# Two transformer layers with top-32 and multi-query attention and mixture-of-experts feed-forwards

A Trainium2 kernel in raw Bass, and a series of changes to it. Each change is traced through the code, then its result is given.

The kernel is built from blocks of phases A, M, B and E, and each block gives every engine its own instruction stream. A phase-A block spends five rounds on the 34 feed-forward tiles of layer 0 and three rounds on 16 attention pairs of layer 0; eight pairs of one layer-1 sequence, `cur`, are woven through the rounds of phases A, M and B. PE computes scores, transposes and products in PSUM, ACT evaluates exponentials and empties banks, DVE searches for the largest scores, and Pool applies gates and masks and forms the low parts of layer-1 projections. Short jobs share the one bank `MI` in the order of the list `uses`, handed over by `mi_full` and `mi_free`. All ordering between engines is by semaphores counted from zero in a block, and `clear_semaphores` zeroes them in a barrier of all engines.

## The inputs

The reference program's inputs, by name, type and shape:

~~~text
L0_attn_x: float32 [16, 256, 128]
L0_attn_Wq: float32 [128, 128]
L0_attn_Wk: float32 [8, 128]
L0_attn_Wv: float32 [8, 128]
L0_ffn_sW1: float32 [1, 128, 512]
L0_ffn_sb1: float32 [1, 512]
L0_ffn_sW2: float32 [1, 512, 128]
L0_ffn_sb2: float32 [1, 128]
L0_ffn_rW1: float32 [15, 128, 256]
L0_ffn_rb1: float32 [15, 256]
L0_ffn_rW2: float32 [15, 256, 128]
L0_ffn_rb2: float32 [15, 128]
L0_ffn_gW: float32 [128, 15]
L0_ffn_gb: float32 [15]
L1_attn_Wq: float32 [128, 128]
L1_attn_bq: float32 [128]
L1_attn_Wk: float32 [128, 128]
L1_attn_bk: float32 [128]
L1_attn_Wv: float32 [128, 128]
L1_attn_bv: float32 [128]
L1_attn_Wo: float32 [128, 128]
L1_attn_bo: float32 [128]
L1_ffn_router_w: float32 [8, 128]
L1_ffn_gate_w: float32 [8, 512, 128]
L1_ffn_up_w: float32 [8, 512, 128]
L1_ffn_down_w: float32 [8, 128, 512]
~~~

## The kernel

This version passes the check below. Parts that the changes do not touch are left out, as marked.

~~~python
from contextlib import ExitStack
import numpy as np
import concourse.bass as bass
from concourse import mybir
F32 = mybir.dt.float32
F32R = mybir.dt.float32r
BF16 = mybir.dt.bfloat16
ALU = mybir.AluOpType
ACT = mybir.ActivationFunctionType
AX_X = mybir.AxisListType.X
P = 128
D = 128
NSEQ, SEQ = 16, 256
NTOK = NSEQ * SEQ
NT = NTOK // P
CH = 512
CT = CH // P
NCH = NTOK // CH
NH, DH = 16, 8
NG, HG = 4, 4
SCALE = float(DH) ** -0.5
TOPK = 32
F_SH, F_R, NE0 = 512, 256, 15
T_SH = F_SH // P
TILES0 = (F_SH + NE0 * F_R) // P
NE1, F1 = 8, 512
TILES1 = NE1 * F1 // P
PER_E1 = F1 // P
EPS = 1e-5
MASKED = -1.0e30
TAKEN = -2.0e30
IS_TAKEN = -1.5e30
NEVER = -3.0e38
ROUNDS = 8
W1C = 3 * P
W0 = 2 * SEQ
R_HI, R_LO_Q, R_LO_K, R_MAX = 0, DH, 2 * DH, 3 * DH
F_ROUNDS = 5
LEAD = 4
def build(nc, A, out):
    GD = nc.dram_tensor("gates_t", (16, NTOK), F32, kind="Internal").ap()
    MD = nc.dram_tensor("masks_t", (NE1, NTOK), F32, kind="Internal").ap()
    with ExitStack() as ctx:
        def sb(name, shape, dt=F32, c=ctx):
            return c.enter_context(nc.sbuf_tensor(name, shape, dt))
        ps = ctx.enter_context(nc.psum_tensor("ps", [P, 8, 512], F32))
        B_H0, B_H1, B_ACC, B_MI, B_S, B_PT, B_O = 0, 1, 2, 3, 4, 6, 7
        S1 = ps[:, B_S:B_S + 2, :]
        PT = ps[:, B_PT, :]
        OB = [ps[:, B_O, 0:SEQ], ps[:, B_O, SEQ:2 * SEQ]]
        MI = ps[:, B_MI, :]
        ACC = ps[:, B_ACC, :]
# ... lines 53 to 90 left out
        def sem(name):
            sems[name] = ctx.enter_context(nc.semaphore(name))
            return sems[name]
# ... lines 94 to 155 left out
        consts = sem("consts")
        numbers = sorted(s.num for s in sems.values())
        assert numbers == list(range(numbers[0], numbers[0] + len(numbers)))
        def clear_semaphores():
            nc.multi_engine_barrier(list(nc.engines.keys()),
                                    sems_to_clear=range(numbers[0], numbers[-1] + 1))
        clear_semaphores()
        def pair_heads(n):
            j, gp = n // 2, n % 2
            return j, (2 * gp, 2 * gp + 1)
        tiles1 = [(g, c, w) for g in range(2) for c, w in ((0, P), (P, 2 * P))]
        L0_PAIRS = 2 * ROUNDS
        def block(i, phase, cur=False, prev=None, nxt=None, tail=None):
            is_a, is_b, is_m = phase == "A", phase == "B", phase == "M"
            prev_is, nxt_is = prev is not None, nxt is not None
            tok0 = i * CH
            chunk = xT[:, bass.ds(tok0, CH)]
            has_tail = tail is not None
            own_tail = has_tail and is_a and not cur
            if is_a:
                def shares(n, of):
                    return [-(-n * (m + 1) // of) + (-n * m // of) for m in range(of)]
                n_steps = shares(TILES0, F_ROUNDS) + shares(L0_PAIRS, ROUNDS - F_ROUNDS)
                is_f = [r < F_ROUNDS for r in range(ROUNDS)]
            else:
                n_steps = [4] * ROUNDS
                is_f = [False] * ROUNDS
            n_rounds = 0 if phase == "E" else ROUNDS
            def steps_of(r):
                base = sum(n_steps[(F_ROUNDS if is_a and r >= F_ROUNDS else 0):r])
                return list(enumerate(range(base, base + n_steps[r])))
            order = [(1, -1)] if prev_is else []
            for r in range(n_rounds):
                if is_a and not is_f[r]:
                    for k, u in steps_of(r):
                        order += [(0, u - 1)] if u else []
                        order += [(1, r - 1)] if k == 1 and cur else []
                    if r == ROUNDS - 1:
                        order += [(0, L0_PAIRS - 1)]
                elif cur and r:
                    order += [(1, r - 1)]
            turn_order = [q for q in order if q[0] == 1]
            def odd_before(pair):
                return sum(1 for q in order[:order.index(pair)] if q[1] % 2 == 1)
            slots = []
            if is_a:
                for u in range(-LEAD, L0_PAIRS):
                    if u + LEAD < L0_PAIRS:
                        slots += [("M", 2 * (u + LEAD)), ("M", 2 * (u + LEAD) + 1)]
                    if u >= 0:
                        slots += [("X", 2 * u), ("X", 2 * u + 1)]
            placed = {}
            def place(r, names, steps=range(ROUNDS)):
                for k, name in zip(steps, names):
                    placed[r, k] = name
            of_prev = ("o1_0", "o1_1", "att1", "y1")
            of_cur = ("qk1_1", "qk1_2", "qk1_3", "v1")
            in_tail = ("o0_0", "o0_1", "o0_2", "o0_3", "ln", "logits", "masks")
            if is_a:
                if cur:
                    place(0, of_cur, (3, 4, 5, 6))
                if prev_is:
                    place(1, of_prev, (3, 4, 5, 6))
                if has_tail and cur:
                    place(0, in_tail[0:2], (1, 2))
                    place(1, in_tail[2:4], (0, 1))
                    place(2, in_tail[4:6], (3, 4))
                    place(3, in_tail[6:7], (0,))
                place(2, ("q0_0", "q0_1"), (5, 6))
                place(3, ("q0_2", "q0_3", "k0", "v0"), (3, 4, 5, 6))
            elif not is_b or cur or prev_is:
                if cur:
                    place(0, of_cur)
                if prev_is:
                    place(1, of_prev)
                if has_tail:
                    place(2, in_tail[0:4])
                    place(3, in_tail[4:6], (1, 2))
                    place(4, in_tail[6:7])
            uses = [placed[k] for k in sorted(placed)]
            if is_a:
                uses += ["ffn"] + [f"m_{v}" for v in range(L0_PAIRS // 2)]
                if own_tail:
                    uses += list(in_tail)
                uses += ["qkn"] if nxt_is else []
            else:
                if is_m:
                    uses += ["total"]
                uses += ["qkn"] if nxt_is else []
                if is_b:
                    uses += ["ffn"]
            std_at, exp_at = ((2, 2), (3, 2)) if is_a else ((3, 0), (4, 0))
            outputs = [name for name in uses if name[:2] in ("o0", "o1")]
            projections = [name for name in uses if name[:2] in ("qk", "q0", "k0")]
            of_layer1 = [name for name in projections if name[:2] == "qk"]
            of_layer0 = [name for name in projections if name[:2] != "qk"]
            def parts_free(act, name):
                n = projections.index(name)
                if n:
                    before = projections[n - 1]
                    if before in of_layer1:
                        act.wait_ge(split1, 2 * of_layer1.index(before) + 2)
                    else:
                        act.wait_ge(split0, of_layer0.index(before) + 1)
            def bank_mine(pe, name):
                if uses.index(name):
                    pe.wait_ge(mi_free, uses.index(name))
            def bank_full(eng, name):
                eng.wait_ge(mi_full, uses.index(name) + 1)
            with nc.Block(no_gpsimd_drain=True) as blk:
                @blk.sync
# ... lines 267 to 295 left out
                def _(pe):
# ... lines 297 to 342 left out
                    def scores1(n):
                        if cur:
                            pe.wait_ge(exp1_done, n)
                        if n % 2 == 0:
                            pe.wait_ge(split1, 2 * of_layer1.index(
                                "qkn" if n == ROUNDS else f"qk1_{n // 2}") + 2)
                        j, groups = pair_heads(n % ROUNDS)
                        for b in range(2):
                            o = S1[:, b, 0:W1C].rearrange("p (a k) -> p a k", k=P)[:, 0:3:2, :]
                            nc.tensor.matmul(o, ident16[:, :],
                                             causal16[:, :].unsqueeze(1).broadcast_to([P, 2, P]),
                                             start=True, stop=True)
                        for c0, w, q0 in ((0, P, 0), (P, 2 * P, P)):
                            for b, g in enumerate(groups):
                                last = nc.tensor.matmul(S1[:, b, c0:c0 + w],
                                                        q1[32 * g:32 * g + 32, j, q0:q0 + P],
                                                        k1[32 * g:32 * g + 32, j, 0:w],
                                                        start=False, stop=True, skip_group_check=True)
                        last.then_inc(scored1, 1)
                    def score_bank(kind, h):
                        k = slots.index((kind, h))
                        if k < 3:
# ... lines 365 to 368 left out
                            else:
                                pe.wait_ge(act_done, TILES0 - 1 + k)
                        else:
                            kind, h = slots[k - 3]
# ... lines 373 to 410 left out
                    def values(pair):
                        layer, n = pair
                        j, groups = pair_heads(n % ROUNDS)
                        if odd_before(pair):
                            pe.wait_ge(o_taken, odd_before(pair))
                        if layer == 1:
                            k = turn_order.index(pair)
                            pe.wait_ge(pts_ready, 2 * k + 2)
                            if n == 0:
                                pe.wait_ge(v1_ready, 1)
                        else:
                            if n == 0:
                                pe.wait_ge(v0_ready, 1)
                            pe.wait_ge(exp0_done, 2 * n + 2)
                        for kt in range(2):
                            for b, g in enumerate(groups):
                                o = OB[layer][32 * g:32 * g + 32, :]
                                if layer == 1:
                                    h = HG * g + j
                                    p = pts[:, k % 2, b, :]
                                    if kt == 0:
                                        last = nc.tensor.matmul(o, vx1[:, 0, h, :], p[:, 0:SEQ],
                                                                start=True, stop=True)
                                    else:
                                        last = nc.tensor.matmul(o[:, P:SEQ], vx1[:, 1, h, :], p[:, SEQ:W1C],
                                                                start=False, stop=True, skip_group_check=True)
                                else:
                                    last = nc.tensor.matmul(o, mqa.vx[:, n // ROUNDS, kt, :],
                                                            mqa.e[:, n % 2, b, kt * SEQ:(kt + 1) * SEQ],
                                                            start=(kt == 0), stop=(kt == 1))
                        last.then_inc(pv_done, 1)
                    def tiles_turned(src):
                        for t in range(CT):
                            last = nc.tensor.transpose(MI[:, t * P:(t + 1) * P], src(t), ident[:, :])
                        last.then_inc(mi_full, 1)
                    def shared(name):
                        bank_mine(pe, name)
                        if name[:2] == "qk":
# ... lines 449 to 478 left out
                        elif name[:2] in ("o0", "o1"):
# ... lines 480 to 482 left out
                            if name == "o0_0" and own_tail:
                                pe.wait_ge(o_taken, odd_before((0, L0_PAIRS - 1)) + 1)
                            ot = ot1 if name[1] == "1" else mqa.ot[:, q // 2]
                            q = q % 2
# ... lines 487 to 520 left out
                        elif name == "total":
                            pe.wait_ge(rsum_ready, 1)
                            nc.tensor.matmul(MI[:, 0:16], ones[:, :], moe.rsum[:, :], start=True, stop=True
                                             ).then_inc(mi_full, 1)
                    def begin_next():
                        scores1(ROUNDS)
                    downs = 0
                    for r in range(n_rounds):
                        last_turned = ((1, r - 1) if cur and r else None) or (
                            (1, -1) if prev_is and r == 0 else None)
                        if is_f[r]:
                            for k, t in steps_of(r):
                                up(t)
                                if last_turned and k in (0, 2):
                                    turn(last_turned, k // 2)
                                while downs < (t - 1 if cur and k == 4 else t - 4):
                                    down(downs)
                                    downs += 1
                                if last_turned and k == 4:
                                    values(last_turned)
                                if cur and k == 5:
                                    scores1(r + 1)
                                if (r, k) in placed:
                                    shared(placed[r, k])
                        elif is_a:
                            if r == F_ROUNDS:
                                for t in range(downs, TILES0):
                                    down(t)
                                pe.wait_ge(w_in, 16)
                                nc.tensor.matmul(ACC, mqa.b2[:, :], mqa.gt, start=False, stop=True
                                                 ).then_inc(down_done, 1)
                                scores0(0)
                                shared("ffn")
                                scores0(1)
                                scores0(2)
                                shared("m_0")
                                scores0(3)
                            for k, u in steps_of(r):
                                if u + LEAD < L0_PAIRS:
                                    scores0(u + LEAD)
                                if u % 2 == 0 and u + 2 < L0_PAIRS:
                                    shared(f"m_{u // 2 + 1}")
                                scores0_turned(u)
                                if cur and k == 1:
                                    turn((1, r - 1), 0)
                                if u:
                                    values((0, u - 1))
                                if cur and k == 1:
                                    if r < ROUNDS - 1:
                                        scores1(r + 1)
                                    turn((1, r - 1), 1)
                                    values((1, r - 1))
                            if r == ROUNDS - 1:
                                values((0, L0_PAIRS - 1))
                                if own_tail:
                                    for name in in_tail:
                                        shared(name)
                                if nxt_is:
                                    shared("qkn")
                                    begin_next()
                        else:
                            for k, t in steps_of(r):
                                if is_b:
                                    gate1(t)
                                if last_turned and k < 2:
                                    turn(last_turned, k)
                                if is_b:
                                    up1(t)
                                    if t:
                                        down1(t - 1)
                                if last_turned and k == 2:
                                    values(last_turned)
                                if cur and k == 2 and r < ROUNDS - 1:
                                    scores1(r + 1)
                                if (r, k) in placed:
                                    shared(placed[r, k])
                                if is_m and (r, k) == (6, 0):
                                    shared("total")
                                if nxt_is and (r, k) == (ROUNDS - 1, 0):
                                    shared("qkn")
                                if nxt_is and (r, k) == (ROUNDS - 1, 2):
# ... lines 602 to 612 left out
                def _(act):
# ... lines 614 to 619 left out
                    def silu(t):
                        act.wait_ge(up_done, 2 * t + 1)
                        if t >= 2:
                            act.wait_ge(gated, t - 1)
                        nc.scalar.activation(moe.sg[:, t % 2, :], ps[:, B_H0, :], ACT.Silu
                                             ).then_inc(act_done, 1)
                    def exp1(n):
                        act.wait_ge(neg_max1, n + 1)
                        act.wait_ge(top_taken, 16 * n + 4)
                        if n >= 2:
                            act.wait_ge(turned, 2 * turn_order.index((1, n - 2)) + 2)
                        elif n == 1 and prev_is:
                            act.wait_ge(turned, 2)
                        for m, (b, c, w) in enumerate(tiles1):
                            last = nc.scalar.activation(e1[:, n % 2, b, c:c + w], S1[:, b, c:c + w], ACT.Exp,
                                                        bias=nm1[:, n % 2, m:m + 1], scale=SCALE)
                        last.then_inc(exp1_done, 1)
                    def exp0(u):
                        if u >= 2:
                            act.wait_ge(pv_done, order.index((0, u - 2)) + 1)
                        for h in (2 * u, 2 * u + 1):
                            act.wait_ge(scored0_t, h + 1)
                            nc.scalar.activation(mqa.e[:, u % 2, h % 2, :], ps[:, slots.index(("X", h)) % 3, :],
                                                 ACT.Exp, scale=SCALE).then_inc(exp0_done, 1)
                    def empty(pair, b):
                        k = turn_order.index(pair)
                        act.wait_ge(turned, 2 * k + b + 1)
                        if k >= 2:
                            act.wait_ge(pv_done, order.index(turn_order[k - 2]) + 1)
                        nc.scalar.activation(pts[:, k % 2, b, :], PT[:, 0:W1C], ACT.Copy
                                             ).then_inc(pts_ready, 1)
                    def output(pair):
                        layer, n = pair
                        if n % 2 == 0:
                            return
                        act.wait_ge(pv_done, order.index(pair) + 1)
                        j = (n % ROUNDS) // 2
                        if layer == 1 and n == 1 and prev_is:
                            act.wait_ge(mi_full, uses.index("o1_1") + 1)
                        dst = ot1[:, j, :] if layer == 1 else mqa.ot[:, n // ROUNDS, j, :]
                        nc.scalar.activation(dst, OB[layer], ACT.Copy).then_inc(o_taken, 1)
                    def project(name, j=None):
# ... lines 662 to 675 left out
                        last.then_inc(mi_free, 1)
                        act.wait_ge(mi_free, uses.index(name) + 1)
                        nc.scalar.sem_inc(proj_ready, 1)
                    def tokens_next():
                        if is_a and has_tail:
                            act.wait_ge(kept, 1)
                        nc.scalar.activation(xw1[:, :], xT[:, bass.ds(nxt, SEQ)], ACT.Copy
                                             ).then_inc(xw1_ready, 1)
                    def shared(name):
                        if name == "qkn":
                            if cur:
                                act.wait_ge(scored1, ROUNDS - 1)
                            project(name, 0)
                        elif name[:3] == "qk1":
                            project(name, int(name[-1]))
                        elif name[:2] in ("q0", "k0"):
                            project(name)
                        elif name == "v1":
                            bank_full(act, name)
                            if prev_is:
                                act.wait_ge(pv_done, 1)
                            nc.scalar.activation(vx1[:, :, :, 0:DH],
                                                 MI[:, 0:SEQ].rearrange("p (q h d) -> p q h d", q=2, d=DH),
                                                 ACT.Copy).then_inc(mi_free, 1)
                            act.wait_ge(mi_free, uses.index(name) + 1)
                            nc.scalar.sem_inc(v1_ready, 1)
                        elif name == "v0":
                            bank_full(act, name)
                            nc.scalar.activation(mqa.vx[:, :, :, 0:DH],
                                                 MI[:, 0:CT * DH].rearrange("p (s q d) -> p s q d", s=2, d=DH),
                                                 ACT.Copy).then_inc(mi_free, 1)
                            act.wait_ge(mi_free, uses.index(name) + 1)
                            nc.scalar.sem_inc(v0_ready, 1)
                        elif name == "att1":
                            bank_full(act, name)
                            nc.scalar.activation(attT[:, :], MI[:, 0:SEQ], ACT.Copy).then_inc(mi_free, 1)
                        elif name == "y1":
                            bank_full(act, name)
                            nc.scalar.activation(s_tiles(prev), MI[:, 0:SEQ].rearrange("p (q d) -> p q d", d=D),
                                                 ACT.Copy).then_inc(mi_free, 1)
                        elif name == "ffn":
                            bank_full(act, name)
                            dst = mqa.g0[:, :, :].rearrange("p t d -> p (t d)") if is_a else chunk
                            nc.scalar.activation(dst, MI, ACT.Silu).then_inc(mi_free, 1)
                        elif name == "ln":
                            bank_full(act, name)
                            nc.scalar.activation(mqa.xtn, MI, ACT.Copy).then_inc(mi_free, 1)
                            act.wait_ge(mi_free, uses.index(name) + 1)
                            nc.scalar.activation(xT[:, bass.ds(tail * CH, CH)], mqa.xtn, ACT.Copy
                                                 ).then_inc(kept, 1)
                        elif name == "masks":
                            bank_full(act, name)
                            nc.scalar.activation(mqa.mkT, MI[0:NE1, :], ACT.Copy).then_inc(mi_free, 1)
                            act.wait_ge(mi_free, uses.index(name) + 1)
                            nc.scalar.sem_inc(mask_t, 1)
                    def tail_std():
                        act.wait_ge(aggr, CT)
                        nc.scalar.activation(mqa.std[:, :], mqa.mv[:, :, 1], ACT.Sqrt, bias=epsb[:, :]
                                             ).then_inc(std_done, 1)
                    def tail_exp():
                        act.wait_ge(lg_dif, 1)
                        nc.scalar.activation(mqa.ex[:, :, :], mqa.dif[:, :, :], ACT.Exp).then_inc(lg_exp, 1)
                    for r in range(n_rounds):
                        last_turned = ((1, r - 1) if cur and r else None) or (
                            (1, -1) if prev_is and r == 0 else None)
                        if is_f[r]:
                            for k, t in steps_of(r):
                                gelu(t)
                                if last_turned and k in (1, 2):
                                    empty(last_turned, k - 1)
                                if has_tail and cur and (r, k) == std_at:
                                    tail_std()
                                if cur and k == 2:
                                    exp1(r)
                                if has_tail and cur and (r, k) == exp_at:
                                    tail_exp()
                                if last_turned and k == 5:
                                    output(last_turned)
                                if (r, k) in placed:
                                    shared(placed[r, k])
                        elif is_a:
                            if r == F_ROUNDS:
                                act.wait_ge(split0, len(of_layer0))
                                for g in range(NG):
                                    e = max(e for e in range(NE0) if e % 4 == g)
                                    act.wait_ge(gated, 2 * e + 2)
                                    nc.scalar.activation(mqa.kg[g], mqa.k[:, :].bitcast(F32), ACT.Copy,
                                                         scale=group[:, g:g + 1]).then_inc(k_ready, 1)
                                shared("ffn")
                            for k, u in steps_of(r):
                                exp0(u)
                                if cur and k == 1:
                                    empty((1, r - 1), 0)
                                if u:
                                    output((0, u - 1))
                                if cur and k == 1:
                                    empty((1, r - 1), 1)
                                    output((1, r - 1))
                                if cur and k == 0:
                                    exp1(r)
                            if r == ROUNDS - 1:
                                output((0, L0_PAIRS - 1))
                                if own_tail:
                                    tail_std()
                                    shared("ln")
                                    tail_exp()
                                    shared("masks")
                                if nxt_is:
                                    tokens_next()
                                    shared("qkn")
                        else:
                            if nxt_is and r == ROUNDS - 1:
                                tokens_next()
                            for k, t in steps_of(r):
                                if is_b:
                                    silu(t)
                                if has_tail and (r, k) == std_at:
                                    tail_std()
                                if cur and k == 0:
                                    exp1(r)
                                if has_tail and (r, k) == exp_at:
                                    tail_exp()
                                if last_turned and k < 2:
                                    empty(last_turned, k)
                                if last_turned and k == 3:
                                    output(last_turned)
                                if (r, k) in placed:
                                    shared(placed[r, k])
                                if nxt_is and (r, k) == (ROUNDS - 1, 0):
                                    shared("qkn")
                            if is_m:
                                act.wait_ge(stage_in[r % 2], 16 * (r // 2 + 1))
                                dst = moe.ghi if r < 4 else moe.uhi
                                nc.scalar.activation(dst[:, (r % 4) * 1024:(r % 4 + 1) * 1024],
                                                     moe.stage[:, r % 2, :], ACT.Copy).then_inc(high_ready, 1)
                    if is_m:
                        act.wait_ge(w_in, 16)
                        act.wait_ge(mean_ready, 4)
# ... lines 814 to 816 left out
                    if is_b:
                        shared("ffn")
                    if phase == "E":
                        empty((1, -1), 0)
                        empty((1, -1), 1)
                        output((1, -1))
# ... lines 823 to 825 left out
                def _(dve):
# ... lines 827 to 833 left out
                    def max0(u):
                        for h in (2 * u, 2 * u + 1):
                            dve.wait_ge(scored0, h + 1)
                            g = 2 * (u % 2) + h % 2
                            nc.vector.reduce_max(mqa.mx[:, u // 2 % 2, :, 32 * g + R_MAX],
                                                 ps[:, slots.index(("M", h)) % 3, :].rearrange(
                                                     "p (q k) -> p q k", k=SEQ), AX_X).then_inc(row_max, 1)
# ... lines 841 to 849 left out
                    def search(n, piece):
# ... lines 851 to 858 left out
                        for m, (b, c, w) in enumerate(tiles1):
                            src = S1[:, b, c:c + w] if k == 0 else xr[:, n % 2, b, c:c + w]
                            if piece % 2 == 0:
                                if k:
                                    dve.wait_ge(top_taken, found - 4 + m + 1)
                                nc.vector.max(top8[:, n % 2, k, m, :], src).then_inc(top_found, 1)
                            else:
                                dve.wait_ge(top_found, found + m + 1)
# ... lines 867 to 880 left out
                    def heads_out(name, dst, att_ready):
# ... lines 882 to 885 left out
                        if done:
                            dve.wait_ge(rc_used, done)
                        rc = rc1[:, :].rearrange("p (j g) -> p j g", j=HG)
                        nc.vector.reciprocal(rc, o[:, :, :, DH]).then_inc(rc_ready, 1)
                        dve.wait_ge(rc_ready, done + 1)
                        nc.vector.tensor_tensor(dst.rearrange("p (g j d) -> p j g d", g=NG, j=HG),
                                                o[:, :, :, 0:DH],
# ... lines 893 to 896 left out
                        nc.vector.sem_inc(mi_free, 1)
                    def shared(name):
                        q = int(name[-1]) if name in outputs else None
                        if name[:2] == "o1":
                            heads_out(name, att1[:, q, :], att1_ready)
                        if name[:2] == "o0":
                            heads_out(name, mqa.att[:, q, :], att0_ready)
                        if name == "o0_3":
                            tail_residual()
                        if name == "logits":
                            tail_choice()
                        if name in of_layer0:
                            n = of_layer0.index(name)
                            dve.wait_ge(proj_ready, projections.index(name) + 1)
                            dst = mqa.k[:, :] if name == "k0" else mqa.q[:, n, :]
                            nc.vector.tensor_tensor(dst, full[:, :], high[:, :].bitcast(F32), ALU.subtract
                                                    ).then_inc(split0, 1)
# ... lines 914 to 935 left out
                    def tail_choice():
# ... lines 937 to 942 left out
                        for t in range(CT):
                            nc.vector.max(mqa.l8[:, t, :], mqa.lg[:, t, :]).then_inc(lg_max, 1)
                        dve.wait_ge(lg_max, CT)
                        nc.vector.tensor_tensor(mqa.dif[:, :, :], mqa.lg[:, :, 0:NE1],
# ... lines 947 to 979 left out
                    for r in range(n_rounds):
                        if is_a and r == F_ROUNDS:
                            dve.wait_ge(down_done, TILES0 + 1)
                            nc.vector.tensor_tensor(mqa.fs[:, :], ACC, mqa.xw[:, :], ALU.add
                                                    ).then_inc(acc_taken, 1)
                            max0(0)
                            max0(1)
                            max0(2)
                            take_off(0)
                            max0(3)
                        steps = steps_of(r)
                        done = 0
                        for k, t in steps:
                            if is_a and not is_f[r] and t + LEAD < L0_PAIRS:
                                max0(t + LEAD)
                            upto = -(-8 * (k + 1) // len(steps))
                            for piece in range(done, upto):
                                search(r, piece)
                            done = upto
                            if is_a and not is_f[r] and t % 2 == 0 and t + 2 < L0_PAIRS:
                                take_off(t // 2 + 1)
                            if is_b:
                                gated_tile(t)
                            if (r, k) in placed:
                                shared(placed[r, k])
                            if has_tail and not own_tail and (r, k) == std_at:
                                tail_norm()
                            if has_tail and not own_tail and (r, k) == (exp_at[0], exp_at[1] + 1):
                                tail_weights()
                        if own_tail and r == ROUNDS - 1:
                            for q in range(CT):
                                shared(f"o0_{q}")
                            tail_norm()
                            tail_choice()
# ... lines 1014 to 1037 left out
                def _(pool):
                    def gate(t):
                        e = (t - T_SH) // 2
                        pool.wait_ge(act_done, t + 1)
                        pool.wait_ge(gate_in[e % 4], 16 * (e // 4 + 1))
                        h = mqa.hb[:, t % 6, :]
                        nc.gpsimd.tensor_tensor(h, h, mqa.gate[:, e % 4, :], ALU.mult).then_inc(gated, 1)
                    def mask(e):
                        if e == 0:
                            pool.wait_ge(split, 2)
                        pool.wait_ge(gate_in[e % 2], 16 * (e // 2 + 1))
                        if e >= 2:
                            pool.wait_ge(up_done, 2 * PER_E1 * (e - 1))
                        for src, dst in ((xhi, moe.xmhi), (xlo, moe.xmlo)):
                            nc.gpsimd.tensor_tensor(dst[:, e % 2, :], src[:, :].bitcast(F32),
                                                    moe.mask[e % 2], ALU.mult).then_inc(masked, 1)
                    def select(n):
                        pool.wait_ge(top_taken, 16 * n + 16)
                        pool.wait_ge(exp1_done, n + 1)
                        nc.gpsimd.tensor_scalar(xr[:, n % 2], xr[:, n % 2], IS_TAKEN, None, ALU.is_lt
                                                ).then_inc(is_taken, 1)
                        pool.wait_ge(is_taken, n + 1)
                        nc.gpsimd.tensor_tensor(e1[:, n % 2], e1[:, n % 2], xr[:, n % 2], ALU.mult
                                                ).then_inc(p_ready, 1)
                    def split_parts(name):
                        pool.wait_ge(proj_ready, projections.index(name) + 1)
                        j = 0 if name == "qkn" else int(name[-1])
                        for m, dst in enumerate((q1, k1)):
                            c = slice(m * SEQ, (m + 1) * SEQ)
                            nc.gpsimd.tensor_tensor(dst[:, j, :], full[:, c], high[:, c].bitcast(F32), ALU.subtract
                                                    ).then_inc(split1, 1)
                    if is_b:
                        mask(0)
                    for r in range(n_rounds):
                        if is_a and is_f[r]:
                            for k, t in steps_of(r):
                                if (r, k) in placed and placed[r, k] in of_layer1:
                                    split_parts(placed[r, k])
                                if t >= T_SH:
                                    gate(t)
                        elif r == 0 and cur:
                            for name in of_layer1:
                                if name != "qkn":
                                    split_parts(name)
                        if is_b and r + 1 < NE1:
                            mask(r + 1)
                        if is_m:
                            pool.wait_ge(high_ready, r + 1)
                            hi, lo = (moe.ghi, moe.glo) if r < 4 else (moe.uhi, moe.ulo)
                            c = slice((r % 4) * 1024, (r % 4 + 1) * 1024)
                            nc.gpsimd.tensor_tensor(lo[:, c], moe.stage[:, r % 2, :],
                                                    hi[:, c].bitcast(F32), ALU.subtract).then_inc(split, 1)
                        if not is_a and cur and r < ROUNDS - 1:
                            select(r)
                        if nxt_is and r == ROUNDS - 1:
                            split_parts("qkn")
        def s_tiles(seq0):
            return sall[:, :, :].rearrange("p t d -> p (t d)")[:, bass.ds(seq0, SEQ)
                                                               ].rearrange("p (q d) -> p q d", d=D)
        class Bufs:
            pass
        phase_a = ExitStack()
        mqa = Bufs()
        mqa.ot = sb("ot0", [P, 2, HG, SEQ])
        mqa.att = sb("att0", [P, CT, D])
        mqa.g0 = sb("g0", [P, CT, D])
        by_expert = sb("by_expert", [64, CH])
        mqa.gt = by_expert[0:16, :]
# ... lines 1106 to 1121 left out
        def sa(name, shape, dt=F32):
            return sb(name, shape, dt, phase_a)
# ... lines 1124 to 1133 left out
        def sp_(name, shape, dt=F32):
            return sb(name, shape, dt, prologue)
# ... lines 1136 to 1154 left out
        XP = NT // 4
# ... lines 1156 to 1162 left out
        with nc.Block(no_gpsimd_drain=True) as blk:
# ... lines 1164 to 1175 left out
            def _(act):
# ... lines 1177 to 1186 left out
                nc.scalar.activation(mqa.w1hi[:, :], raw[:, :], ACT.Copy).then_inc(split, 1)
                act.wait_ge(w_in, 16 * len(weights))
                nc.scalar.activation(ident16[:, :], ident[:, :], ACT.Copy)
                nc.scalar.activation(causal16[:, :], cst[:, :], ACT.Copy)
# ... lines 1191 to 1215 left out
            def _(dve):
# ... lines 1217 to 1240 left out
                for t in range(NT):
                    nc.vector.max(l8[:, t, :], lg[:, t, :]).then_inc(lg_max, 1)
                dve.wait_ge(lg_max, NT)
                nc.vector.tensor_tensor(dif[:, :, :], lg[:, :, 0:NE0],
# ... lines 1245 to 1264 left out
            def _(pe):
                pe.wait_ge(w_in, 16 * len(weights))
                for q in range(NCH):
                    pe.wait_ge(xn_ready, CT * (q + 1))
# ... lines 1269 to 1353 left out
def kernel(**inputs):
# ... lines 1355 to 1399 left out
    for name, v in host.items():
        arrays[f"in_{name}_dram"] = v
        aps[name] = nc.dram_tensor(f"in_{name}_dram", v.shape, mybir.dt.from_np(v.dtype),
                                   kind="ExternalInput").ap()
    out = nc.dram_tensor("out_0_dram", (NTOK, D), F32, kind="ExternalOutput").ap()
# ... lines 1405 to 1408 left out
~~~

## The check

Each version is built for the chip and then run in the instruction-level simulator with its race detector on. The run must end, and the outputs must be finite and agree with the reference within bounds. A version can fail by a data race (a PSUM bank conflict among them), a semaphore race, a deadlock, NaN or inf, wrong values, a read of memory that it has not written, or a refusal by the build. The simulator fills memory that was never written with NaN and refuses most reads of bytes that still belong to an earlier tile.

## Change 1, to the kernel above

~~~diff
--- before.py
+++ after.py
@@ -35,7 +35,9 @@
 W1C = 3 * P
 W0 = 2 * SEQ
 R_HI, R_LO_Q, R_LO_K, R_MAX = 0, DH, 2 * DH, 3 * DH
+STEPS_A = [7, 7, 7, 7, 6, 7, 5, 4]
 F_ROUNDS = 5
+EARLY = 2
 LEAD = 4
 def build(nc, A, out):
     GD = nc.dram_tensor("gates_t", (16, NTOK), F32, kind="Internal").ap()
@@ -173,9 +175,7 @@
             has_tail = tail is not None
             own_tail = has_tail and is_a and not cur
             if is_a:
-                def shares(n, of):
-                    return [-(-n * (m + 1) // of) + (-n * m // of) for m in range(of)]
-                n_steps = shares(TILES0, F_ROUNDS) + shares(L0_PAIRS, ROUNDS - F_ROUNDS)
+                n_steps = STEPS_A
                 is_f = [r < F_ROUNDS for r in range(ROUNDS)]
             else:
                 n_steps = [4] * ROUNDS
@@ -992,7 +992,7 @@
                         for k, t in steps:
                             if is_a and not is_f[r] and t + LEAD < L0_PAIRS:
                                 max0(t + LEAD)
-                            upto = -(-8 * (k + 1) // len(steps))
+                            upto = max(done, -(-8 * (k + 1) // len(steps)))
                             for piece in range(done, upto):
                                 search(r, piece)
                             done = upto
@@ -1075,12 +1075,14 @@
                                     split_parts(placed[r, k])
                                 if t >= T_SH:
                                     gate(t)
-                        elif r == 0 and cur:
-                            for name in of_layer1:
-                                if name != "qkn":
-                                    split_parts(name)
+                        elif not is_a:
+                            for k, _ in steps_of(r):
+                                if placed.get((r, k)) in of_layer1:
+                                    split_parts(placed[r, k])
                         if is_b and r + 1 < NE1:
                             mask(r + 1)
+                        if nxt_is and r == ROUNDS - 1:
+                            split_parts("qkn")
                         if is_m:
                             pool.wait_ge(high_ready, r + 1)
                             hi, lo = (moe.ghi, moe.glo) if r < 4 else (moe.uhi, moe.ulo)
@@ -1089,8 +1091,6 @@
                                                     hi[:, c].bitcast(F32), ALU.subtract).then_inc(split, 1)
                         if not is_a and cur and r < ROUNDS - 1:
                             select(r)
-                        if nxt_is and r == ROUNDS - 1:
-                            split_parts("qkn")
         def s_tiles(seq0):
             return sall[:, :, :].rearrange("p t d -> p (t d)")[:, bass.ds(seq0, SEQ)
                                                                ].rearrange("p (q d) -> p q d", d=D)
~~~

The phase-A step counts become the fixed list `STEPS_A`, and Pool's `split_parts` calls outside phase A follow `placed`, with "qkn" moved ahead of the phase-M stage split. Two things are to be checked: whether `STEPS_A` covers `TILES0` and `L0_PAIRS` exactly with every step the engines use present, and whether the `proj_ready` wait for "qkn" depends on nothing that Pool issues after it.

`TILES0` is (512 + 15·256) / 128 = 34 and `L0_PAIRS` is 16. The first five entries of `STEPS_A` are 7, 7, 7, 7, 6, sum 34; the last three are 7, 5, 4, sum 16. `steps_of` restarts at `F_ROUNDS`, so rounds 5 to 7 take pairs 0–6, 7–11 and 12–15. Feed-forward rounds all reach step 5, rounds 0 to 3 also reach the step 6 that `place` uses, and the last three all reach the step 1 that `cur` uses. `order` is built from the same `steps_of`. DVE's `upto` ends at 8 for 7, 5 and 4 steps, so all eight pieces run once.

Outside phase A, `place(0, of_cur)` puts "qk1_1" to "qk1_3" at steps 0 to 2 of round 0, so Pool makes the same three calls in the same order. In round 7 neither `mask` nor `select` runs; only the phase-M split now follows "qkn". ACT calls `shared("qkn")` at step 0, ahead of that round's `stage_in` wait and `high_ready` increment. With `cur`, its `scored1` wait of 7 is met by `scores1(1)` to `scores1(7)`, the last issued in PE's round 6. Pool's splits of rounds 0 to 6 come earlier, so `proj_ready` arrives without the eighth.

Verdict: it passes the check.

Result: the version passed the check.

## Change 2, to the kernel above

~~~diff
--- before.py
+++ after.py
@@ -780,7 +780,6 @@
                                     shared("ln")
                                     tail_exp()
                                     shared("masks")
-                                if nxt_is:
                                     tokens_next()
                                     shared("qkn")
                         else:
~~~

On ACT, the closing `tokens_next()` and `shared("qkn")` of phase A move from the `nxt_is` condition to the `own_tail` condition. Two things are to be checked: whether `xw1_ready`, `mi_free` and `proj_ready` still receive every "qkn" increment that PE and Pool wait for in blocks with `cur`, and whether every block with `own_tail` has a `nxt` for `tokens_next` to read.

`own_tail = has_tail and is_a and not cur` is false in any block with `cur`. Take a phase-A block with `cur` and `nxt`: ACT's last job is `output((0, L0_PAIRS - 1))`, and neither `tokens_next()` nor `shared("qkn")` follows. `projections` there is "qk1_1" to "qk1_3", "q0_0" to "q0_3", "k0" and "qkn". ACT runs `project` for the first eight, so `proj_ready` stops at 8, and `xw1_ready` stays at 0 for PE, which still calls `shared("qkn")` under `nxt_is`.

Pool calls `split_parts("qkn")` under `nxt_is and r == ROUNDS - 1` and waits for `projections.index(name) + 1`, which is 9. ACT has left the block's work and stands at a barrier of all engines between blocks. Pool cannot reach that barrier before the ninth increment, and ACT's next `project` lies behind it. ACT waits for Pool, and Pool waits for ACT.

Under `own_tail` with `nxt` set, both calls still run as written. That place does not touch the block with `cur`, which never ends.

Verdict: it deadlocks.

Result: the version deadlocked.

~~~text
DeadlockException: Deadlock detected!
simulate(): machine quiescent with 15 timeline(s) still parked — deadlock:
  Core 0: ACT waits for PL, PL waits for ACT.
  The program has branches, so an instruction said to be still to come may never run.
  Core 0: ACT is stuck at I-3689 (EventSemaphore): barrier_Pool_Activation_PE_DVE_SP_release (Sem97) is 0 and must be >= 1. PL I-3697 (EventSemaphore, just before kernel.py:160) would add 4, but comes 4 instructions after I-3677, where PL is stuck; 12 more instructions would add to it.
  Core 0: PL is stuck at I-3677 (TensorTensor, kernel.py:1066): proj_ready (Sem114) is 8 and must be >= 9. ACT I-4675 (EventSemaphore, just before kernel.py:618) would add 1, but comes 25 instructions after I-3689, where ACT is stuck; 18 more instructions would add to it.
[cut]
~~~

## Change 3, to the kernel above

~~~diff
--- before.py
+++ after.py
@@ -575,9 +575,8 @@
                                 if own_tail:
                                     for name in in_tail:
                                         shared(name)
-                                if nxt_is:
                                     shared("qkn")
-                                    begin_next()
+                                begin_next()
                         else:
                             for k, t in steps_of(r):
                                 if is_b:
~~~

On PE, the closing `shared("qkn")` of phase A now runs only under `own_tail`, and `begin_next()` runs in every phase-A block. Two things are to be checked: whether every phase-A block reaching `begin_next()` has "qkn" in `of_layer1`, and whether PE fills `MI` and raises `mi_full` for each "qkn" that ACT waits on in blocks with `cur`.

`uses += ["qkn"] if nxt_is else []` still lists the job, whoever runs it. In a phase-A block with `cur` and `nxt`, `of_layer1` is "qk1_1", "qk1_2", "qk1_3", "qkn", so `scores1(ROUNDS)` finds the name at index 3. Its wait is `split1` of 2·3 + 2 = 8. Pool raises `split1` twice per name, so the first three names bring it to 6.

In the same block `own_tail` is false because `cur` is set, so PE skips `shared("qkn")` and goes straight to `begin_next()`. "qkn" is the last entry of `uses`, and nothing that PE issues in the block fills `MI` or raises `mi_full` for it. ACT still runs `shared("qkn")` under `nxt_is`, and its `project` has no full bank to read, so `proj_ready` stays at 8: three "qk1" names, four "q0" names and "k0".

Pool's `split_parts("qkn")` needs `proj_ready` of 9. PE waits for Pool's `split1`, Pool waits for ACT's `proj_ready`, and ACT waits for PE's `mi_full`. The circle is closed and the block never ends.

Verdict: it deadlocks.

Result: the version deadlocked.

~~~text
DeadlockException: Deadlock detected!
simulate(): machine quiescent with 19 timeline(s) still parked — deadlock:
  Core 0: PE waits for PL, PL waits for ACT, ACT waits for PE.
  The program has branches, so an instruction said to be still to come may never run.
  Core 0: PE is stuck at I-2556 (Matmult, kernel.py:352): split1 (Sem115) is 6 and must be >= 8. PL I-3683 (TensorTensor, kernel.py:1066) would add 1, but PL is stuck at it; 31 more instructions would add to it.
  Core 0: PL is stuck at I-3683 (TensorTensor, kern
~~~
